# A change to a kernel

A Trainium2 kernel in Tile. Each change is traced through the code before it is run; then its result is given, and at the end why.

## The inputs

The reference program's inputs, by name, type and shape:

~~~text
L0_attn_a_x: float32 [16, 256, 128]
L0_attn_a_Wq: float32 [128, 128]
L0_attn_a_bq: float32 [128]
L0_attn_a_Wk: float32 [128, 128]
L0_attn_a_bk: float32 [128]
L0_attn_a_Wv: float32 [128, 128]
L0_attn_a_bv: float32 [128]
L0_attn_a_Wp: float32 [128, 128]
L0_attn_a_bp: float32 [128]
L0_attn_b_Wq: float32 [128, 128]
L0_attn_b_bq: float32 [128]
L0_attn_b_Wk: float32 [128, 128]
L0_attn_b_bk: float32 [128]
L0_attn_b_Wv: float32 [128, 128]
L0_attn_b_bv: float32 [128]
L0_attn_b_Wo: float32 [128, 128]
L0_attn_b_bo: float32 [128]
L0_attn_b_rel_emb: float32 [257, 8]
L0_ffn_gate_weight: float32 [8, 128]
L0_ffn_w1: float32 [8, 512, 128]
L0_ffn_b1: float32 [8, 512]
L0_ffn_w2: float32 [8, 128, 512]
L0_ffn_b2: float32 [8, 128]
~~~

## The kernel

This version passes the check below. Parts that the changes do not touch are left out, as marked.

~~~python
from contextlib import ExitStack
import numpy as np
import concourse.bass as bass
import concourse.tile as tile
from concourse import mybir
from concourse._compat import with_exitstack
F32 = mybir.dt.float32
I32 = mybir.dt.int32
AF = mybir.ActivationFunctionType
ALU = mybir.AluOpType
AX = mybir.AxisListType
PSUM = bass.MemoryType.PSUM
DRAM = bass.MemoryType.DRAM
P = 128
NB, T, C = 16, 256, 128
NH, DH = 16, 8
NG, NJ = 4, 4
NTILE = NB * T // P
NE, HID = 8, 512
NHC = HID // P
TOPK = 4 * 128 * 6
NLOG = NB * T * NE
NEED = float(NLOG - TOPK + 1)
CH = 512
NCHUNK = NB * T // CH
EARLY = 2 * NE
SCALE = DH**-0.5
EPS = 1e-5
MAXREL = 128
QB = 8
NQB = T // QB
NU = NQB // 4
STRIP = T + (NQB - 1) * QB
CONSTS = {}
def _consts():
    p = np.arange(P)
    parts = {
        "ident": np.eye(P),
        "mask": p[:, None] // DH % DH == np.arange(DH)[None, :],
    }
    at = 0
    for name, a in parts.items():
        CONSTS[name] = (at, at + a.shape[1])
        at += a.shape[1]
    return np.concatenate([a.astype(np.float32) for a in parts.values()], axis=1)
_CONSTS = _consts()
VECS = {
    "a_bq": NG, "a_bk": NG, "a_bv": 1, "b_bq": 1, "b_bk": 1, "b_bv": 1,
    "gw": NE, "b1": NE * NHC, "b2": NE,
}
HEAD = _CONSTS.shape[1] + sum(VECS.values())
@with_exitstack
def hybrid_kernel(ctx: ExitStack, tc: tile.TileContext, io):
    nc = tc.nc
    cpool = ctx.enter_context(tc.tile_pool(name="cpool", bufs=1))
    small = ctx.enter_context(tc.tile_pool(name="small", bufs=4))
    dpool = ctx.enter_context(tc.tile_pool(name="dpool", bufs=2, space=DRAM))
    def load(name, shape, queue, src=None):
        t = cpool.tile(shape, F32, tag=name, name=name)
        queue.dma_start(t, io[name] if src is None else src)
        return t
    xr = io["x"].rearrange("(b t p) c -> b p t c", b=NB, p=P)
    outr = io["out"].rearrange("(b t p) c -> b p t c", b=NB, p=P)
    xs = [load("x0", [P, T // P, C], nc.sync, xr[0])]
    head = load("head", [P, HEAD], nc.scalar)
    a_w = load("a_w", [P, 4, C], nc.sync)
    for b in range(1, NB):
        xs.append(load(f"x{b}", [P, T // P, C], nc.sync, xr[b]))
    a_bp = load("a_bp", [P, C], nc.scalar, io["a_bp"].partition_broadcast(P))
    b_bo = load("b_bo", [P, C], nc.scalar, io["b_bo"].partition_broadcast(P))
    b_w = load("b_w", [P, 4, C], nc.sync)
    w1 = load("w1", [P, NE * HID], nc.sync)
    w2 = load("w2", [P, NE * NHC, C], nc.sync)
    wa = {n: a_w[:, i, :] for i, n in enumerate("qkvp")}
    wb = {n: b_w[:, i, :] for i, n in enumerate("qkvo")}
    def const(name):
        lo, hi = CONSTS[name]
        return head[:, lo:hi]
    at, vecs = _CONSTS.shape[1], {}
    for n, width in VECS.items():
        vecs[n] = head[:, at : at + width]
        at += width
    a_bq, a_bk, a_bv, b_bq, b_bk, b_bv, gw, b1, b2 = (vecs[n] for n in VECS)
    ident = const("ident")
    power = cpool.tile([P, T // P], F32, tag="power", name="power")
    nc.gpsimd.memset(power, -0.5)
    ones = cpool.tile([P, P], F32, tag="ones", name="ones")
    xn2 = [cpool.tile([P, CH], F32, tag=f"xn2_{i}", name=f"xn2_{i}") for i in range(NCHUNK)]
    logits = cpool.tile([P, NTILE, NE], F32, tag="logits", name="logits")
    def evac(dst, src, on_act):
        if on_act:
            nc.scalar.copy(dst, src)
        else:
            nc.vector.tensor_copy(dst, src)
    def normalise(b):
        n = T // P
        stats = small.tile([P, n, 6], F32, tag="stats", name=f"stats{b}")
        mv = small.tile([P, n, 2], F32, tag="mv", name=f"mv{b}")
# ... lines 99 to 101 left out
        ve = small.tile([P, n], F32, tag="ve", name=f"ve{b}")
        rstd = small.tile([P, n], F32, tag="rstd", name=f"rstd{b}")
        nc.gpsimd.tensor_scalar(ve, mv[:, :, 1], EPS, None, ALU.add)
        nc.gpsimd.tensor_tensor(rstd, ve, power, ALU.pow)
        xn = small.tile([P, n, C], F32, tag="xn", name=f"xn{b}")
# ... lines 107 to 112 left out
    def layernorm(b, dst, psum, mb=1):
        xn = normalise(b)
        yield
        yield from channels(xn, dst, psum, mb)
    def channels(xn, dst, psum, mb):
        pt = psum.tile([P, T], F32, tag="m", name="lnT", bufs=mb)
        for t in range(T // P):
            nc.tensor.transpose(pt[:, t * P : (t + 1) * P], xn[:, t, :], ident)
        nc.vector.tensor_copy(dst, pt)
        yield
    def gate_logits(b, psum, mb=1):
        half = b % 2
        dst = xn2[b // 2][:, half * T : (half + 1) * T]
        yield from layernorm(b, dst, psum, mb)
        pl = psum.tile([P, T // P, NE], F32, tag="m", name=f"pl{b}", bufs=mb)
        for t in range(T // P):
            nc.tensor.matmul(
                pl[:, t, :], dst[:, t * P : (t + 1) * P], gw, start=True, stop=True
            )
        nc.vector.tensor_copy(logits[:, b * 2 : b * 2 + 2, :], pl)
        yield
    def attention_a(place, filling):
        with ExitStack() as st:
            wpool = st.enter_context(tc.tile_pool(name="a_w", bufs=1))
            pool = st.enter_context(tc.tile_pool(name="a_2", bufs=2))
            work = st.enter_context(tc.tile_pool(name="a_3", bufs=3))
            psum = st.enter_context(tc.tile_pool(name="a_ps", bufs=1, space=PSUM))
            wT = {}
            for n in "qk":
                wT[n] = wpool.tile([P, NG, NJ, 32], F32, tag=f"w{n}", name=f"w{n}")
                nc.gpsimd.memset(wT[n], 0.0)
            nms = []
            for i in range(4):
                nm = wpool.tile([P, 2, NJ, 32], F32, tag=f"nm{i}", name=f"a_nm{i}")
# ... lines 147 to 149 left out
            for i in range(3):
                va = wpool.tile([P, 2, NH, 32], F32, tag=f"va{i}", name=f"a_va{i}")
# ... lines 152 to 156 left out
            for n in "qkvp":
                w = wa[n]
                alpha = small.tile([P, 1], F32, tag="alpha", name=f"alpha_{n}")
# ... lines 160 to 163 left out
                s = pool.tile([P, C], F32, tag="sgn", name=f"sgn_{n}")
# ... lines 165 to 169 left out
                pt = psum.tile([P, C], F32, tag="m", name=f"wT_{n}", bufs=2)
                nc.tensor.transpose(pt, s, ident)
                if n in "vp":
                    wT[n] = wpool.tile([P, C], F32, tag=f"w{n}", name=f"w{n}")
# ... lines 174 to 180 left out
            bq = wpool.tile([P, NG], F32, tag="bqs", name="bqs")
            nc.vector.tensor_scalar(bq, a_bq, SCALE, None, ALU.mult)
            q, k, va, xnT, qaug, probs, heads, ys, yTs = ({} for _ in range(9))
            def half_bank(name):
                return psum.tile([P, T], F32, tag="m", name=name, bufs=2)
            def channels(b, pt):
                for t in range(2):
                    nc.tensor.transpose(pt[:, t * P : (t + 1) * P], xns[b][:, t, :], ident)
                yield
                xnT[b] = pool.tile([P, T], F32, tag="xnT", name=f"a_xnT{b}")
                nc.vector.tensor_copy(xnT[b], pt)
            def project(b, n, half):
                dst, bias = (q, bq) if n == "q" else (k, a_bk)
                if not half:
                    dst[b] = work.tile([P, NG, T], F32, tag=f"{n}s", name=f"a_{n}s{b}")
                pp = psum.tile([P, 2, T], F32, tag="m", name=f"a_p{n}{b}_{half}", bufs=2)
# ... lines 197 to 208 left out
            def project_v(b):
                pv = psum.tile([P, 2, C], F32, tag="m", name=f"a_pv{b}", bufs=2)
                for t in range(2):
                    nc.tensor.matmul(
                        pv[:, t, :], xnT[b][:, t * P : (t + 1) * P], wT["v"],
                        start=True, stop=True,
                    )
                yield
                va[b] = vas[b % 3]
                nc.scalar.copy(
                    va[b][:, :, :, 0:DH], pv.rearrange("p t (h d) -> p t h d", d=DH)
                )
            def scores(G, j):
                b, g = divmod(G, NG)
                rows = slice(32 * j, 32 * j + 32)
                sc = psum.tile([P, 2, T], F32, tag="s", name=f"a_s{G}_{j}", bufs=3)
                for t in range(2):
                    nc.tensor.matmul(
                        sc[:, t, :], q[b][rows, g, t * P : (t + 1) * P], k[b][rows, g, :],
                        start=True, stop=True,
                    )
                    yield
                nc.vector.tensor_reduce(
                    nms[G % 4][:, :, j, 0:1].rearrange("p t o -> p (t o)"),
                    sc, AX.X, ALU.max, negate=True,
                )
            def maxima(G, pm):
                b, g = divmod(G, NG)
                for t in range(2):
                    nc.tensor.transpose(
                        pm[:, t * P : (t + 1) * P],
                        nms[G % 4][:, t].rearrange("p j e -> p (j e)"), ident,
                    )
                yield
                qaug[G] = work.tile([P, T], F32, tag="qa", name=f"a_qa{G}")
                nc.vector.tensor_tensor(qaug[G], q[b][:, g, :], pm, ALU.add)
            def exponentials(G, j):
                b, g = divmod(G, NG)
                rows = slice(32 * j, 32 * j + 32)
                sc = psum.tile([P, 2, T], F32, tag="t", name=f"a_t{G}_{j}", bufs=3)
# ... lines 249 to 254 left out
                pT = work.tile([P, 2, T], F32, tag="pT", name=f"a_pT{G}_{j}", bufs=14)
                nc.scalar.activation(pT, sc, AF.Exp)
                probs[G, j] = pT
            def values(b, half):
                po = psum.tile([P, 2, T], F32, tag="m", name=f"a_o{b}_{half}", bufs=2)
                for i in range(2):
                    g = 2 * half + i
                    for t in range(2):
                        for j in range(NJ):
                            nc.tensor.matmul(
                                po[32 * j : 32 * j + 32, i, :], va[b][:, t, NJ * g + j, :],
                                probs[b * NG + g, j][:, t, :], start=t == 0, stop=t == 1,
                            )
                if not half:
                    heads[b] = work.tile([P, NG, T], F32, tag="oT", name=f"a_oT{b}")
                nc.scalar.copy(heads[b][:, 2 * half : 2 * half + 2, :], po)
            def tokens(b, t):
                if not t:
                    ys[b] = work.tile([P, 2, NH, DH], F32, tag="y", name=f"a_y{b}")
                po = psum.tile([P, NH, 32], F32, tag="m", name=f"a_oq{b}_{t}", bufs=2)
                for g in range(NG):
                    nc.tensor.transpose(
                        po[:, NJ * g : NJ * g + NJ, :].rearrange("p h e -> p (h e)"),
                        heads[b][:, g, t * P : (t + 1) * P], ident,
                    )
                yield
                rs = small.tile([P, NH], F32, tag="rs", name=f"a_rs{b}_{t}")
                nc.vector.reciprocal(rs, po[:, :, DH])
                nc.vector.tensor_tensor(
                    ys[b][:, t], po[:, :, 0:DH],
                    rs.unsqueeze(2).to_broadcast([P, NH, DH]), ALU.mult,
                )
            def turn_back(b, py):
                for t in range(2):
                    nc.tensor.transpose(
                        py[:, t * P : (t + 1) * P],
                        ys[b][:, t].rearrange("p h d -> p (h d)"), ident,
                    )
                yield
                yTs[b] = work.tile([P, T], F32, tag="yT", name=f"a_yT{b}")
                nc.vector.tensor_scalar(yTs[b], py, a_bv, None, ALU.add)
                nc.gpsimd.tensor_tensor(
                    xs[b], xs[b], a_bp.unsqueeze(1).to_broadcast([P, 2, C]), ALU.add
                )
            def project_out(b, pp):
                for t in range(2):
                    nc.tensor.matmul(
                        pp[:, t * P : (t + 1) * P], yTs[b][:, t * P : (t + 1) * P],
                        wT["p"], start=True, stop=True,
                    )
                yield
                nc.vector.tensor_tensor(
                    xs[b], xs[b], pp.rearrange("p (t c) -> p t c", c=C), ALU.add
                )
                xns[b] = normalise(b)
            def gate_channels(b, pt):
                dst = xn2[b // 2][:, b % 2 * T : (b % 2 + 1) * T]
                for t in range(2):
                    nc.tensor.transpose(pt[:, t * P : (t + 1) * P], xns[b][:, t, :], ident)
                yield
                nc.vector.tensor_copy(dst, pt)
            def gate(b, pl):
                pl = pl[:, 0 : 2 * NE].rearrange("p (t e) -> p t e", e=NE)
                for t in range(2):
                    at = b % 2 * T + t * P
                    nc.tensor.matmul(
                        pl[:, t, :], xn2[b // 2][:, at : at + P], gw, start=True, stop=True
                    )
                yield
                nc.vector.tensor_copy(logits[:, b * 2 : b * 2 + 2, :], pl)
            def together(*parts):
                parts = list(parts)
                while parts:
                    parts = [g for g in parts if next(g, parts) is None]
            def of(b):
                return 0 <= b < NB
# ... lines 331 to 338 left out
            for i in range(NG * (NB + 3)):
                b = i // NG
                for half in range(2):
# ... lines 342 to 352 left out
                    if i >= n + 2 and len(own) < 20:
                        own.append(next(filling))
                    if slot == 1 and of(b - 1):
                        values(b - 1, 0)
                    if slot == 5 and of(b - 1):
                        values(b - 1, 1)
                    if not half:
                        bank = psum.tile([P, 2, T], F32, tag="m", name=f"a_m{i}", bufs=2)
                        parts = []
                        if 1 <= i < n + 1:
                            parts.append(maxima(i - 1, bank[:, 0]))
                        piece, of_batch = (
                            (gate_channels, b - 3), (turn_back, b - 2), (project_out, b - 2),
                            (gate, b - 3),
                        )[slot // 2]
                        if of(of_batch):
                            parts.append(piece(of_batch, bank[:, 1]))
                        together(*parts)
                    if of(b + 1):
# ... lines 372 to 378 left out
                        if slot == 6:
                            together(project_v(b + 1))
                    if slot == 5 and of(b + 2):
                        xns[b + 2] = normalise(b + 2)
                    if slot == 7 and of(b - 1):
                        for t in range(2):
                            together(tokens(b - 1, t))
    def attention_b(outer):
        wpool = outer.enter_context(tc.tile_pool(name="b_w", bufs=1))
        pools = [outer.enter_context(tc.tile_pool(name="b_1", bufs=1))]
        half = T - 1
        ext = wpool.tile([DH, 2 * T - 1], F32, tag="ext", name="ext")
        lo = half - MAXREL
        mid = 2 * MAXREL + 1
        nc.sync.dma_start(ext[:, lo : lo + mid], io["relT"])
        nc.vector.tensor_copy(ext[:, 0:lo], ext[:, lo : lo + 1].to_broadcast([DH, lo]))
        nc.vector.tensor_copy(
            ext[:, lo + mid :],
            ext[:, lo + mid - 1 : lo + mid].to_broadcast([DH, 2 * T - 1 - lo - mid]),
        )
        strip = wpool.tile([P, STRIP], F32, tag="strip", name="strip")
        for i in range(P // DH):
            at = QB - 1 - i % QB
            nc.sync.dma_start(strip[DH * i : DH * (i + 1), :], ext[:, at : at + STRIP])
        vas = []
        for i in range(2):
            va = wpool.tile([P, 2, NH, 32], F32, tag=f"va{i}", name=f"b_va{i}")
            nc.gpsimd.memset(va, 0.0)
            nc.gpsimd.memset(va[:, :, :, DH : DH + 1], 1.0)
            vas.append(va)
        mask = const("mask")
        batch, probs, turned, heads, ys = {}, {}, {}, {}, {}
        def prologue(b):
            xnT = wpool.tile([P, T], F32, tag="xnT", name=f"b_xnT{b}", bufs=2)
            xn = normalise(b)
            yield
            yield from channels(xn, xnT, *banks[-1])
            pool = pools[b % 2]
            pq = banks[-1][0].tile([P, 2, T], F32, tag="m", name=f"b_pqk{b}", bufs=banks[-1][1])
            for i, n in enumerate("qk"):
                nc.tensor.matmul(pq[:, i, :], wb[n], xnT, start=True, stop=True)
            qT = pool.tile([P, QB, NQB], F32, tag="qT", name=f"b_qT{b}")
            qv = qT.rearrange("p q n -> p n q")
            nc.vector.tensor_scalar(
                qv, pq[:, 0, :].rearrange("p (n q) -> p n q", q=QB),
                b_bq, SCALE, ALU.add, ALU.mult,
            )
            kT = pool.tile([P, T], F32, tag="kT", name=f"b_kT{b}")
            nc.scalar.activation(kT, pq[:, 1, :], AF.Identity, bias=b_bk, scale=1.0)
            qs = dpool.tile([P, QB, NQB], F32, tag="qs", name=f"b_qs{b}")
            nc.sync.dma_start(qs, qT)
            z = pool.tile([P, DH, NQB], F32, tag="z", name=f"b_z{b}")
            for r in range(2):
                for q in range(QB):
                    at = 64 * r + DH * q
                    nc.sync.dma_start(
                        z[at : at + DH],
                        qs[64 * r : 64 * r + 64, q].rearrange("(h d) n -> d h n", d=DH),
                    )
            qd = pool.tile([P, NQB, DH, QB], F32, tag="qd", name=f"b_qd{b}")
            qb_ = pool.tile([P, NQB, DH, QB], F32, tag="qb", name=f"b_qb{b}")
            nh = NQB // 2
            full = [P, nh, DH, QB]
            for n in range(0, NQB, nh):
                nc.gpsimd.tensor_tensor(
                    qd[:, n : n + nh],
                    qv[:, n : n + nh].unsqueeze(2).to_broadcast(full),
                    mask.unsqueeze(1).unsqueeze(3).to_broadcast(full),
                    ALU.mult,
                )
            zv = z.rearrange("p h n -> p n h")
            for n in range(0, NQB, nh):
                nc.gpsimd.tensor_tensor(
                    qb_[:, n : n + nh],
                    zv[:, n : n + nh].unsqueeze(3).to_broadcast(full),
                    mask.unsqueeze(1).unsqueeze(1).to_broadcast(full),
                    ALU.mult,
                )
            va = vas[b % 2]
            batch[b] = (qd, qb_, kT, va)
            yield
            pv = banks[-1][0].tile([P, 2, C], F32, tag="m", name=f"b_pv{b}", bufs=banks[-1][1])
            for t in range(2):
                nc.tensor.matmul(
                    pv[:, t, :], xnT[:, t * P : (t + 1) * P], wb["v"],
                    start=True, stop=True,
                )
            nc.scalar.copy(
                va[:, :, :, 0:DH], pv.rearrange("p t (h d) -> p t h d", d=DH)
            )
            yield
        started = []
        def begin(psum):
            def pieces():
                first, second = prologue(0), prologue(1)
                next(first)
                yield
                next(first)
                next(second)
                yield
                next(first)
                yield
                next(first)
                next(second)
                started.append(second)
                yield
            if not begun:
                banks.append((psum, 2))
                begun.append(pieces())
            return begun[0]
        begun, banks = [], []
        def run(place, filling):
            with ExitStack() as st:
                main(st, place, filling)
        def main(st, place, filling):
            pools.append(st.enter_context(tc.tile_pool(name="b_2", bufs=1)))
            pool = st.enter_context(tc.tile_pool(name="b_4", bufs=2))
            work = st.enter_context(tc.tile_pool(name="b_3", bufs=3))
            psum = st.enter_context(tc.tile_pool(name="b_ps", bufs=1, space=PSUM))
            banks.append((psum, 4))
            def scores(U):
                b, i = divmod(U, NU)
                qd, qb_, kT, _ = batch[b]
                sc = [
                    psum.tile([P, 2, T], F32, tag="s", name=f"b_s{U}_{r}", bufs=4)
                    for r in range(2)
                ]
                for u in range(2):
                    for rel in range(2):
                        for r in range(2):
                            rows = slice(64 * r, 64 * r + 64)
                            for c in range(2):
                                n = 4 * i + 2 * u + c
                                u0 = STRIP - T - QB * n
                                nc.tensor.matmul(
                                    sc[r][64 * c : 64 * c + 64, u, :],
                                    (qb_ if rel else qd)[rows, n].rearrange(
                                        "p h q -> p (h q)"
                                    ),
                                    strip[rows, u0 : u0 + T] if rel else kT[rows, :],
                                    start=not rel, stop=bool(rel),
                                )
                probs[U] = []
                for r in range(2):
                    nm = small.tile([P, 2], F32, tag="nm", name=f"b_nm{U}_{r}", bufs=8)
                    nc.vector.tensor_reduce(nm, sc[r], AX.X, ALU.max, negate=True)
                    pr = work.tile([P, 2, T], F32, tag="pr", name=f"b_pr{U}_{r}", bufs=8)
                    for u in range(2):
                        nc.scalar.activation(
                            pr[:, u, :], sc[r][:, u, :], AF.Exp,
                            bias=nm[:, u : u + 1], scale=1.0,
                        )
                    probs[U].append(pr)
            def turn(U, r):
                half, i = divmod(U, NU // 2)
                if i == 0 and r == 0:
                    turned[half] = [
                        pool.tile(
                            [P, 2, NQB // 4, 2, DH, QB], F32, tag=f"pT{k}",
                            name=f"b_pT{half}_{k}",
                        )
                        for k in range(2)
                    ]
                pr = probs[U][r]
                pt = psum.tile([P, 2, 2, P], F32, tag="m", name=f"b_t{U}_{r}", bufs=4)
                for kt in range(2):
                    for u in range(2):
                        nc.tensor.transpose(
                            pt[:, kt, u], pr[:, u, kt * P : (kt + 1) * P], ident
                        )
                evac(
                    turned[half][r][:, :, 2 * i : 2 * i + 2].rearrange(
                        "p k u c h q -> p k u (c h q)"
                    ),
                    pt, on_act=i % 2 == 1,
                )
            def values(b, t):
                va = batch[b][3]
                po = psum.tile([P, NG, P], F32, tag="m", name=f"b_o{b}_{t}", bufs=4)
                for g in range(NG):
                    for kt in range(2):
                        for j in range(NJ):
                            r, h = divmod(NJ * g + j, DH)
                            nc.tensor.matmul(
                                po[32 * j : 32 * j + 32, g, :], va[:, kt, NJ * g + j, :],
                                turned[2 * b + t][r][:, kt, :, :, h].rearrange(
                                    "p u c q -> p (u c) q"
                                ),
                                start=kt == 0, stop=kt == 1,
                            )
                oT = work.tile([P, NG, P], F32, tag="oT", name=f"b_oT{b}_{t}", bufs=2)
                nc.scalar.copy(oT, po)
                heads[b, t] = oT
            def tokens(b, t):
                if t == 0:
                    ys[b] = work.tile([P, 2, NH, DH], F32, tag="y", name=f"b_y{b}", bufs=2)
                po = psum.tile([P, NH, 32], F32, tag="m", name=f"b_oq{b}_{t}", bufs=4)
                for g in range(NG):
                    nc.tensor.transpose(
                        po[:, NJ * g : NJ * g + NJ, :].rearrange("p h e -> p (h e)"),
                        heads[b, t][:, g, :], ident,
                    )
                rs = small.tile([P, NH], F32, tag="rs", name=f"b_rs{b}_{t}")
                nc.vector.reciprocal(rs, po[:, :, DH])
                nc.vector.tensor_tensor(
                    ys[b][:, t], po[:, :, 0:DH],
                    rs.unsqueeze(2).to_broadcast([P, NH, DH]), ALU.mult,
                )
            def epilogue(b):
                nc.gpsimd.tensor_tensor(
                    xs[b], xs[b], b_bo.unsqueeze(1).to_broadcast([P, 2, C]), ALU.add
                )
                py = psum.tile([P, T], F32, tag="m", name=f"b_py{b}", bufs=4)
                for t in range(2):
                    nc.tensor.transpose(
                        py[:, t * P : (t + 1) * P],
                        ys[b][:, t].rearrange("p h d -> p (h d)"), ident,
                    )
                yT = work.tile([P, T], F32, tag="yT", name=f"b_yT{b}", bufs=2)
                nc.vector.tensor_scalar(yT, py, b_bv, None, ALU.add)
                yield
                pp = psum.tile([P, 2, C], F32, tag="m", name=f"b_pp{b}", bufs=4)
                for t in range(2):
                    nc.tensor.matmul(
                        pp[:, t, :], yT[:, t * P : (t + 1) * P], wb["o"],
                        start=True, stop=True,
                    )
                nc.vector.tensor_tensor(xs[b], xs[b], pp, ALU.add)
                gate = gate_logits(b, psum, 4)
                next(gate)
                yield
                yield from gate
            st.enter_context(tc.manual_schedule(engines={mybir.EngineType.PE}))
            def advance(g):
                return g is not None and next(g, g) is None
            ahead = started
            per = NU // 2
            background, own = [], []
            for step in range(per * (NB + 2)):
                b, i = divmod(step, per)
                if step < per * NB:
                    for u in range(2):
                        scores(2 * step + u)
                turning = []
                if 1 <= step <= per * NB:
                    turning = [(2 * step - 2 + u, r) for u in range(2) for r in range(2)]
                for U, r in turning[:2]:
                    turn(U, r)
                background = [g for g in background if advance(g)]
                if ahead and i in (0, 1) and not advance(ahead[0]):
                    ahead.pop(0)
                if i == 1 and 0 <= b - 1 < NB:
                    tokens(b - 1, 1)
                    background.append(epilogue(b - 1))
                if i == 2 and b + 2 < NB:
                    ahead = [prologue(b + 2)]
                    advance(ahead[0])
                if i == 3:
                    if ahead:
                        advance(ahead[0])
                    if b < NB:
                        tokens(b, 0)
                for U, r in turning[2:]:
                    turn(U, r)
                if step >= per * NB:
                    place["h"] = (epool, 5, psum, "s", 4)
                    place["y"] = (psum, "s", 4)
                    place["raw"] = (epool, 4)
                    for _ in range(min(4, 20 - len(own))):
                        own.append(next(filling))
                if i == 0 and 0 <= b - 1 < NB:
                    values(b - 1, 1)
                if i == 2 and b < NB:
                    values(b, 0)
        return begin, run
    def h_unit(place, c, e, k):
        pool, bufs, psum, tag, mb = place["h"]
        ph = psum.tile([P, CH], F32, tag=tag, name=f"ph{c}_{e}_{k}", bufs=mb)
        m = e * NHC + k
        nc.tensor.matmul(ph, w1[:, m * P : (m + 1) * P], xn2[c], start=True, stop=True)
        hT = pool.tile([P, CH], F32, tag="hT", name=f"hT{c}_{e}_{k}", bufs=bufs)
        nc.scalar.activation(
            hT, ph, AF.Gelu_apprx_tanh, bias=b1[:, m : m + 1], scale=1.0
        )
        return hT
    def y_unit(place, c, e, hs):
        psum, tag, mb = place["y"]
        py = psum.tile([P, CH], F32, tag=tag, name=f"py{c}_{e}", bufs=mb)
        for k in range(NHC):
            nc.tensor.matmul(
                py, w2[:, e * NHC + k, :], hs[k], start=k == 0, stop=k == NHC - 1
            )
        return py
    def early(place, raw):
        prev = None
        for i in range(EARLY + 1):
            c, e = divmod(i, NE)
            hs = []
            for k in range(NHC):
                if i < EARLY:
                    hs.append(h_unit(place, c, e, k))
                    yield
                if k == 0 and prev is not None:
                    py = y_unit(place, *prev)
                    pool, bufs = place["raw"]
                    y = pool.tile([P, CH], F32, tag="raw", name=f"raw{i}", bufs=bufs)
                    nc.scalar.activation(
                        y, py, AF.Identity, bias=b2[:, prev[1] : prev[1] + 1], scale=1.0
                    )
                    raw.append(y)
                    yield
            prev = (c, e, hs)
    def experts(last, place, raw, filling, middle):
        with ExitStack() as st:
            hpool = st.enter_context(tc.tile_pool(name="f_h", bufs=1))
            pool = st.enter_context(tc.tile_pool(name="f_2", bufs=2))
            psum = st.enter_context(tc.tile_pool(name="f_ps", bufs=1, space=PSUM))
            lf = logits.rearrange("p t e -> p (t e)")
            kth = []
            def count(threshold, name):
                ge = small.tile([P, NTILE * NE], F32, tag="ge", name=f"ge{name}", bufs=2)
                cnt = small.tile([P, 1], F32, tag="cnt", name=f"cnt{name}")
                nc.vector.tensor_scalar(
                    ge, lf, threshold, 0.0, ALU.is_ge, ALU.add, accum_out=cnt
                )
                pc = psum.tile([P, 1], F32, tag="c", name=f"pc{name}")
                nc.tensor.matmul(pc, ones, cnt, start=True, stop=True)
                return pc
            def search():
                pc = count(0.0, "s")
                f = small.tile([P, 1], I32, tag="f", name="f_s")
                nc.vector.tensor_scalar(f, pc, NEED, -1.0, ALU.is_lt, ALU.mult)
                cand = small.tile([P, 1], I32, tag="cand", name="cand_s")
                nc.vector.tensor_scalar(cand, f, 1 << 30, None, ALU.bitwise_xor)
                yield
                for bit in range(30, -1, -1):
                    pc = count(cand.bitcast(F32), bit)
                    d = small.tile([P, 1], I32, tag="d", name=f"d{bit}")
# ... lines 717 to 719 left out
                    if bit:
                        nxt = small.tile([P, 1], I32, tag="cand", name=f"cand{bit}")
# ... lines 722 to 724 left out
                    new = small.tile([P, 1], I32, tag="f", name=f"f{bit}")
# ... lines 726 to 729 left out
            def broadcast_gates(c, e):
                gb = pool.tile([P, CH], F32, tag="gb", name=f"gb{c}_{e}", bufs=7)
                nc.sync.dma_start(
                    gb.rearrange("p (t k) -> p t k", k=P),
                    gd[c * 4 * NE : (c + 1) * 4 * NE, :]
                    .rearrange("(t e) k -> e t k", e=NE)[e]
                    .partition_broadcast(P),
                )
                return gb
            accs = {}
            def gated(c, e, y, bias):
                gb = broadcast_gates(c, e)
                if e == 0:
                    accs[c] = pool.tile([P, CH], F32, tag="acc", name=f"acc{c}", bufs=2)
                    dst = accs[c]
                else:
                    dst = pool.tile([P, CH], F32, tag="gy", name=f"gy{c}_{e}")
# ... lines 747 to 752 left out
            def residual(c):
                pr = psum.tile([P, 4, C], F32, tag="m", name=f"f_pr{c}", bufs=2)
                for t in range(4):
                    nc.tensor.transpose(pr[:, t, :], accs[c][:, t * P : (t + 1) * P], ident)
                for j in range(2):
                    b = 2 * c + j
                    nc.vector.tensor_tensor(
                        xs[b], xs[b], pr[:, 2 * j : 2 * j + 2, :], ALU.add
                    )
                    if last:
                        nc.sync.dma_start(outr[b], xs[b])
# ... lines 764 to 771 left out
            gates = pool.tile([P, NTILE * NE], F32, tag="gates", name="gates", bufs=1)
# ... lines 773 to 775 left out
            gd = dpool.tile([NTILE * NE, P], F32, tag="gd", name="gd")
            for j in range(2):
                pg = psum.tile([P, P], F32, tag="m", name=f"pg{j}", bufs=2)
                nc.tensor.transpose(pg, gates[:, j * P : (j + 1) * P], ident)
                gT = pool.tile([P, P], F32, tag="gT", name=f"gT{j}")
# ... lines 781 to 804 left out
    epool = ctx.enter_context(tc.tile_pool(name="epool", bufs=1))
    def fill():
        place, raw = {}, []
        return place, raw, early(place, raw)
    ahead = fill()
# ... lines 810 to 813 left out
        ahead = fill()
        run(*ahead[::2])
    experts(True, *ahead, None)
def _spread(v, extra):
    out = np.zeros((NJ, 32, NG), np.float32)
    out[:, 0] = extra
    out[:, 1 : 1 + DH] = v.reshape(NG, NJ, DH).transpose(1, 2, 0)
    return out.reshape(P, NG)
def kernel(**inputs):
# ... lines 823 to 850 left out
    for name, v in arrays.items():
        v = np.ascontiguousarray(v)
        sent[f"in_{name}"] = v
        io[name] = nc.dram_tensor(
            f"in_{name}", v.shape, mybir.dt.from_np(v.dtype), kind="ExternalInput"
        ).ap()
    io["out"] = nc.dram_tensor("out_x", (NB * T, C), F32, kind="ExternalOutput").ap()
# ... lines 858 to 862 left out
~~~

## The check

Each version is built for the chip and then run in the instruction-level simulator with its race detector on. The run must end, and the outputs must be finite and agree with the reference within bounds. A version can fail by a data race, a semaphore race, a deadlock, NaN or inf, wrong values, a read of memory that it has not written, or a refusal by the build. The simulator fills memory that was never written with NaN and refuses most reads of bytes that still belong to an earlier tile. Tile gives a tile its slot at its first write; tiles of one tag take their slots in the order in which the code first writes them, while other ready work may be reordered; a deadlock over slots is found when the kernel is built.

## Change 1, to the kernel above

~~~diff
--- before.py
+++ after.py
@@ -30,13 +30,15 @@
 QB = 8
 NQB = T // QB
 NU = NQB // 4
-STRIP = T + (NQB - 1) * QB
+RB = 4
+NRB = T // RB
+STRIP = T + (NRB - 1) * RB
 CONSTS = {}
 def _consts():
     p = np.arange(P)
     parts = {
         "ident": np.eye(P),
-        "mask": p[:, None] // DH % DH == np.arange(DH)[None, :],
+        "mask": p[:, None] // DH % NJ == np.arange(NJ)[None, :],
     }
     at = 0
     for name, a in parts.items():
@@ -398,7 +400,7 @@
         )
         strip = wpool.tile([P, STRIP], F32, tag="strip", name="strip")
         for i in range(P // DH):
-            at = QB - 1 - i % QB
+            at = RB - 1 - i % RB
             nc.sync.dma_start(strip[DH * i : DH * (i + 1), :], ext[:, at : at + STRIP])
         vas = []
         for i in range(2):
@@ -406,6 +408,11 @@
             nc.gpsimd.memset(va, 0.0)
             nc.gpsimd.memset(va[:, :, :, DH : DH + 1], 1.0)
             vas.append(va)
+        def spread_tile(pool, i):
+            t = pool.tile([P, NQB, 2, NJ, 2, RB], F32, tag="qb", name=f"b_qb{i}")
+            nc.gpsimd.memset(t, 0.0)
+            return t
+        qbs = [spread_tile(wpool, 0)]
         mask = const("mask")
         batch, probs, turned, heads, ys = {}, {}, {}, {}, {}
         def prologue(b):
@@ -417,40 +424,40 @@
             pq = banks[-1][0].tile([P, 2, T], F32, tag="m", name=f"b_pqk{b}", bufs=banks[-1][1])
             for i, n in enumerate("qk"):
                 nc.tensor.matmul(pq[:, i, :], wb[n], xnT, start=True, stop=True)
-            qT = pool.tile([P, QB, NQB], F32, tag="qT", name=f"b_qT{b}")
-            qv = qT.rearrange("p q n -> p n q")
+            qT = pool.tile([P, RB, NRB], F32, tag="qT", name=f"b_qT{b}")
             nc.vector.tensor_scalar(
-                qv, pq[:, 0, :].rearrange("p (n q) -> p n q", q=QB),
+                qT.rearrange("p q n -> p n q"),
+                pq[:, 0, :].rearrange("p (n q) -> p n q", q=RB),
                 b_bq, SCALE, ALU.add, ALU.mult,
             )
             kT = pool.tile([P, T], F32, tag="kT", name=f"b_kT{b}")
             nc.scalar.activation(kT, pq[:, 1, :], AF.Identity, bias=b_bk, scale=1.0)
-            qs = dpool.tile([P, QB, NQB], F32, tag="qs", name=f"b_qs{b}")
+            qs = dpool.tile([P, RB, NRB], F32, tag="qs", name=f"b_qs{b}")
             nc.sync.dma_start(qs, qT)
-            z = pool.tile([P, DH, NQB], F32, tag="z", name=f"b_z{b}")
-            for r in range(2):
-                for q in range(QB):
-                    at = 64 * r + DH * q
+            z = pool.tile([P, NJ, NRB], F32, tag="z", name=f"b_z{b}")
+            for r in range(4):
+                for q in range(RB):
+                    at = 32 * r + DH * q
                     nc.sync.dma_start(
                         z[at : at + DH],
-                        qs[64 * r : 64 * r + 64, q].rearrange("(h d) n -> d h n", d=DH),
-                    )
-            qd = pool.tile([P, NQB, DH, QB], F32, tag="qd", name=f"b_qd{b}")
-            qb_ = pool.tile([P, NQB, DH, QB], F32, tag="qb", name=f"b_qb{b}")
-            nh = NQB // 2
-            full = [P, nh, DH, QB]
-            for n in range(0, NQB, nh):
+                        qs[32 * r : 32 * r + 32, q].rearrange("(h d) n -> d h n", d=DH),
+                    )
+            qd = pool.tile([P, NQB, NJ, 2, RB], F32, tag="qd", name=f"b_qd{b}")
+            qb_ = qbs[b % 2]
+            full = [P, NQB, NJ, RB]
+            for f in range(2):
                 nc.gpsimd.tensor_tensor(
-                    qd[:, n : n + nh],
-                    qv[:, n : n + nh].unsqueeze(2).to_broadcast(full),
+                    qd[:, :, :, f],
+                    qT[:, :, f : NRB : 2].rearrange("p q n -> p n q").unsqueeze(2)
+                    .to_broadcast(full),
                     mask.unsqueeze(1).unsqueeze(3).to_broadcast(full),
                     ALU.mult,
                 )
-            zv = z.rearrange("p h n -> p n h")
-            for n in range(0, NQB, nh):
+            for f in range(2):
                 nc.gpsimd.tensor_tensor(
-                    qb_[:, n : n + nh],
-                    zv[:, n : n + nh].unsqueeze(3).to_broadcast(full),
+                    qb_[:, :, f, :, f],
+                    z[:, :, f : NRB : 2].rearrange("p h n -> p n h").unsqueeze(3)
+                    .to_broadcast(full),
                     mask.unsqueeze(1).unsqueeze(1).to_broadcast(full),
                     ALU.mult,
                 )
@@ -495,84 +502,93 @@
             pool = st.enter_context(tc.tile_pool(name="b_4", bufs=2))
             work = st.enter_context(tc.tile_pool(name="b_3", bufs=3))
             psum = st.enter_context(tc.tile_pool(name="b_ps", bufs=1, space=PSUM))
-            banks.append((psum, 4))
+            banks.append((psum, 3))
+            qbs.append(spread_tile(pools[1], 1))
             def scores(U):
-                b, i = divmod(U, NU)
-                qd, qb_, kT, _ = batch[b]
-                sc = [
-                    psum.tile([P, 2, T], F32, tag="s", name=f"b_s{U}_{r}", bufs=4)
-                    for r in range(2)
-                ]
-                for u in range(2):
-                    for rel in range(2):
-                        for r in range(2):
-                            rows = slice(64 * r, 64 * r + 64)
-                            for c in range(2):
-                                n = 4 * i + 2 * u + c
-                                u0 = STRIP - T - QB * n
-                                nc.tensor.matmul(
-                                    sc[r][64 * c : 64 * c + 64, u, :],
-                                    (qb_ if rel else qd)[rows, n].rearrange(
-                                        "p h q -> p (h q)"
-                                    ),
-                                    strip[rows, u0 : u0 + T] if rel else kT[rows, :],
-                                    start=not rel, stop=bool(rel),
-                                )
-                probs[U] = []
-                for r in range(2):
-                    nm = small.tile([P, 2], F32, tag="nm", name=f"b_nm{U}_{r}", bufs=8)
-                    nc.vector.tensor_reduce(nm, sc[r], AX.X, ALU.max, negate=True)
-                    pr = work.tile([P, 2, T], F32, tag="pr", name=f"b_pr{U}_{r}", bufs=8)
-                    for u in range(2):
+                lanes = []
+                if U < total:
+                    sc[U] = [
+                        psum.tile([P, 2, T], F32, tag="s", name=f"b_s{U}_{k}", bufs=5)
+                        for k in range(2)
+                    ]
+                    lanes += [(U, 0), (U, 1)]
+                if U:
+                    lanes += [(U - 1, 2), (U - 1, 3)]
+                for step in range(3):
+                    for c in range(4):
+                        for unit, r in lanes:
+                            b, i = divmod(unit, NU)
+                            qd, qb_, kT, _ = batch[b]
+                            rows, n = slice(32 * r, 32 * r + 32), 4 * i + c
+                            if step:
+                                stationary = qb_[rows, n, step - 1]
+                                u0 = STRIP - T - RB * (2 * n + step - 1)
+                                moving = strip[rows, u0 : u0 + T]
+                            else:
+                                stationary, moving = qd[rows, n], kT[rows, :]
+                            nc.tensor.matmul(
+                                sc[unit][r % 2][32 * c : 32 * c + 32, r // 2, :],
+                                stationary.rearrange("p h f q -> p (h f q)"), moving,
+                                start=step == 0, stop=step == 2,
+                            )
+                if not U:
+                    return
+                probs[U - 1] = []
+                for k, s in enumerate(sc.pop(U - 1)):
+                    nm = small.tile([P, 2], F32, tag="nm", name=f"b_nm{U}_{k}", bufs=8)
+                    nc.vector.tensor_reduce(nm, s, AX.X, ALU.max, negate=True)
+                    pr = work.tile([P, 2, T], F32, tag="pr", name=f"b_pr{U}_{k}", bufs=8)
+                    for f in range(2):
                         nc.scalar.activation(
-                            pr[:, u, :], sc[r][:, u, :], AF.Exp,
-                            bias=nm[:, u : u + 1], scale=1.0,
+                            pr[:, f, :], s[:, f, :], AF.Exp,
+                            bias=nm[:, f : f + 1], scale=1.0,
                         )
-                    probs[U].append(pr)
-            def turn(U, r):
+                    probs[U - 1].append(pr)
+            def turn(U, k):
                 half, i = divmod(U, NU // 2)
-                if i == 0 and r == 0:
+                if i == 0 and k == 0:
                     turned[half] = [
                         pool.tile(
-                            [P, 2, NQB // 4, 2, DH, QB], F32, tag=f"pT{k}",
-                            name=f"b_pT{half}_{k}",
+                            [P, 2, 2, NU // 2, 4, NJ, QB], F32, tag=f"pT{m}",
+                            name=f"b_pT{half}_{m}",
                         )
-                        for k in range(2)
+                        for m in range(2)
                     ]
-                pr = probs[U][r]
-                pt = psum.tile([P, 2, 2, P], F32, tag="m", name=f"b_t{U}_{r}", bufs=4)
+                pr = probs[U][k]
+                pt = psum.tile([P, 2, 2, P], F32, tag="m", name=f"b_t{U}_{k}", bufs=3)
                 for kt in range(2):
-                    for u in range(2):
+                    for f in range(2):
                         nc.tensor.transpose(
-                            pt[:, kt, u], pr[:, u, kt * P : (kt + 1) * P], ident
+                            pt[:, kt, f], pr[:, f, kt * P : (kt + 1) * P], ident
                         )
                 evac(
-                    turned[half][r][:, :, 2 * i : 2 * i + 2].rearrange(
-                        "p k u c h q -> p k u (c h q)"
-                    ),
-                    pt, on_act=i % 2 == 1,
-                )
-            def values(b, t):
+                    turned[half][k][:, :, :, i].rearrange("p k f c h q -> p (k f) (c h q)"),
+                    pt.rearrange("p k f e -> p (k f) e"),
+                    on_act=k == 1,
+                )
+            def values(b, t, half):
                 va = batch[b][3]
-                po = psum.tile([P, NG, P], F32, tag="m", name=f"b_o{b}_{t}", bufs=4)
-                for g in range(NG):
+                po = psum.tile([P, 2, P], F32, tag="m", name=f"b_o{b}_{t}_{half}", bufs=3)
+                for i in range(2):
+                    g = 2 * half + i
                     for kt in range(2):
                         for j in range(NJ):
-                            r, h = divmod(NJ * g + j, DH)
                             nc.tensor.matmul(
-                                po[32 * j : 32 * j + 32, g, :], va[:, kt, NJ * g + j, :],
-                                turned[2 * b + t][r][:, kt, :, :, h].rearrange(
+                                po[32 * j : 32 * j + 32, i, :], va[:, kt, NJ * g + j, :],
+                                turned[2 * b + t][g % 2][:, kt, g // 2, :, :, j].rearrange(
                                     "p u c q -> p (u c) q"
                                 ),
                                 start=kt == 0, stop=kt == 1,
                             )
-                oT = work.tile([P, NG, P], F32, tag="oT", name=f"b_oT{b}_{t}", bufs=2)
-                nc.scalar.copy(oT, po)
-                heads[b, t] = oT
+                if not half:
+                    heads[b, t] = work.tile(
+                        [P, NG, P], F32, tag="oT", name=f"b_oT{b}_{t}", bufs=2
+                    )
+                nc.scalar.copy(heads[b, t][:, 2 * half : 2 * half + 2], po)
             def tokens(b, t):
                 if t == 0:
                     ys[b] = work.tile([P, 2, NH, DH], F32, tag="y", name=f"b_y{b}", bufs=2)
-                po = psum.tile([P, NH, 32], F32, tag="m", name=f"b_oq{b}_{t}", bufs=4)
+                po = psum.tile([P, NH, 32], F32, tag="m", name=f"b_oq{b}_{t}", bufs=3)
                 for g in range(NG):
                     nc.tensor.transpose(
                         po[:, NJ * g : NJ * g + NJ, :].rearrange("p h e -> p (h e)"),
@@ -584,72 +600,73 @@
                     ys[b][:, t], po[:, :, 0:DH],
                     rs.unsqueeze(2).to_broadcast([P, NH, DH]), ALU.mult,
                 )
-            def epilogue(b):
+            def turn_back(b):
                 nc.gpsimd.tensor_tensor(
                     xs[b], xs[b], b_bo.unsqueeze(1).to_broadcast([P, 2, C]), ALU.add
                 )
-                py = psum.tile([P, T], F32, tag="m", name=f"b_py{b}", bufs=4)
+                py = psum.tile([P, T], F32, tag="m", name=f"b_py{b}", bufs=3)
                 for t in range(2):
                     nc.tensor.transpose(
                         py[:, t * P : (t + 1) * P],
                         ys[b][:, t].rearrange("p h d -> p (h d)"), ident,
                     )
-                yT = work.tile([P, T], F32, tag="yT", name=f"b_yT{b}", bufs=2)
-                nc.vector.tensor_scalar(yT, py, b_bv, None, ALU.add)
-                yield
-                pp = psum.tile([P, 2, C], F32, tag="m", name=f"b_pp{b}", bufs=4)
+                yTs[b] = work.tile([P, T], F32, tag="yT", name=f"b_yT{b}", bufs=2)
+                nc.vector.tensor_scalar(yTs[b], py, b_bv, None, ALU.add)
+            def project_out(b):
+                pp = psum.tile([P, 2, C], F32, tag="m", name=f"b_pp{b}", bufs=3)
                 for t in range(2):
                     nc.tensor.matmul(
-                        pp[:, t, :], yT[:, t * P : (t + 1) * P], wb["o"],
+                        pp[:, t, :], yTs[b][:, t * P : (t + 1) * P], wb["o"],
                         start=True, stop=True,
                     )
                 nc.vector.tensor_tensor(xs[b], xs[b], pp, ALU.add)
-                gate = gate_logits(b, psum, 4)
-                next(gate)
-                yield
-                yield from gate
+                gates[b] = gate_logits(b, psum, 3)
+                next(gates[b])
+            def gate(b):
+                next(gates[b])
+            def ahead(b):
+                next(coming[b])
+            sc, yTs, gates = {}, {}, {}
+            coming = {1: started[0]}
             st.enter_context(tc.manual_schedule(engines={mybir.EngineType.PE}))
-            def advance(g):
-                return g is not None and next(g, g) is None
-            ahead = started
-            per = NU // 2
-            background, own = [], []
-            for step in range(per * (NB + 2)):
-                b, i = divmod(step, per)
-                if step < per * NB:
-                    for u in range(2):
-                        scores(2 * step + u)
-                turning = []
-                if 1 <= step <= per * NB:
-                    turning = [(2 * step - 2 + u, r) for u in range(2) for r in range(2)]
-                for U, r in turning[:2]:
-                    turn(U, r)
-                background = [g for g in background if advance(g)]
-                if ahead and i in (0, 1) and not advance(ahead[0]):
-                    ahead.pop(0)
-                if i == 1 and 0 <= b - 1 < NB:
-                    tokens(b - 1, 1)
-                    background.append(epilogue(b - 1))
-                if i == 2 and b + 2 < NB:
-                    ahead = [prologue(b + 2)]
-                    advance(ahead[0])
-                if i == 3:
-                    if ahead:
-                        advance(ahead[0])
-                    if b < NB:
-                        tokens(b, 0)
-                for U, r in turning[2:]:
-                    turn(U, r)
-                if step >= per * NB:
-                    place["h"] = (epool, 5, psum, "s", 4)
-                    place["y"] = (psum, "s", 4)
+            total = NB * NU
+            table = [
+                [],
+                [(tokens, -1, 0), (gate, -2)],
+                [(ahead, 1)],
+                [],
+                [(gate, -2)],
+                [(tokens, -1, 1), (ahead, 1)],
+                [(turn_back, -1), (ahead, 2)],
+                [(project_out, -1)],
+            ]
+            columns = {0: (-1, 0, 1), 3: (-1, 1, 0), 4: (-1, 1, 1), 7: (0, 0, 0)}
+            own = []
+            for U in range(total + 2 * NU):
+                b, i = divmod(U, NU)
+                if U <= total:
+                    scores(U)
+                if i == 4 and b + 2 < NB:
+                    coming[b + 2] = prologue(b + 2)
+                    next(coming[b + 2])
+                turning = 3 <= U < total + 3
+                others = [e for e in table[i] if 0 <= b + e[1] < NB]
+                others = [e for e in others if e[0] is not ahead or b + e[1] > 0]
+                for k in range(2):
+                    if turning:
+                        turn(U - 3, k)
+                    for f, d, *rest in others[k : k + 1]:
+                        f(b + d, *rest)
+                if U > total:
+                    place["h"] = (epool, 5, psum, "s", 5)
+                    place["y"] = (psum, "s", 5)
                     place["raw"] = (epool, 4)
-                    for _ in range(min(4, 20 - len(own))):
+                    for _ in range(min(3, 20 - len(own))):
                         own.append(next(filling))
-                if i == 0 and 0 <= b - 1 < NB:
-                    values(b - 1, 1)
-                if i == 2 and b < NB:
-                    values(b, 0)
+                if i in columns:
+                    d, *rest = columns[i]
+                    if 0 <= b + d < NB:
+                        values(b + d, *rest)
         return begin, run
     def h_unit(place, c, e, k):
         pool, bufs, psum, tag, mb = place["h"]
~~~

### Trace

1. Hunks in order.
- Constants: `RB = 4`, `NRB = 64`, `STRIP = 256 + 63*4 = 508`; `mask` becomes [128, 4], so `HEAD` shrinks by 4.
- `strip` offset: `at = 3 - i % 4`.
- `spread_tile`: tag "qb", [P, 32, 2, 4, 2, 4], memset to 0; `qbs[0]` in `wpool`, `qbs[1]` in `pools[1]`.
- `prologue`: new shapes for `qT`, `qs`, `z`, `qd`; 16 DMAs; GpSimd writes into `qbs[b % 2]`.
- PSUM: tag "m" 3 bufs, tag "s" 5 bufs.
- `scores`: four 32-row lanes over two units, three steps.
- `turn`, `values`: new `turned` layout; `values` split in halves.
- `epilogue` split into `turn_back`, `project_out`, `gate`; a new table-driven loop.

2. Strip bounds. `ext` has 511 columns; the largest read is 3 + 508 = 511, which fits. `u0 = 252 - 4*(2n + step - 1)` runs from 252 (n=0, step 1) to 0 (n=31, step 2); 252 + 256 = 508. For block m and partition group q, the `ext` column is 252 - 4m + k + 3 - q = 255 + k - (4m + q), the same relative index as before.

3. Space. PSUM: "s" tiles are 512 fp32, one bank, 5 bufs; "m" 3 bufs; 8 banks in total. SBUF per partition: `qb` was 32·8·8·4 = 8 KiB and is 32·2·4·2·4·4 = 8 KiB; `qd` falls from 8 KiB to 4 KiB; `turned` is 2·2·4·4·4·8·4 = 8 KiB against 2·8·2·8·8·4 = 8 KiB. Nothing grows beyond 16 bytes of `strip`.

4. Values of the operands. `qT[p, q, m]` holds token 4m + q. `qd[p, n, h, f, q]` is token 8n + 4f + q, masked by `p // 8 % 4 == h`. `z[32r + 8q + d, h, m]` is head 4r + h, token 4m + q. `qb_[:, n, f, h, f, q']` is `z[h, 2n + f]` masked by q == q'; the entries with unequal f stay at the memset zero and are never rewritten. Step 1 adds the bias to the f=0 columns with block 2n, step 2 to the f=1 columns with block 2n + 1. The arithmetic agrees. All GpSimd operands are in SBUF with three free dims.

5. Can one group's `start` clear another's bits? The Trainium skill, page "PSUM — Partial Sum Buffer", states that a first matmul clears the bits of the whole bank on the quadrants it writes. In `scores(U)`, lanes (U,0) and (U,1) write column half 0 of `sc[U][0]` and `sc[U][1]`; lanes (U-1,2) and (U-1,3) write half 1 of `sc[U-1][0]` and `[1]`. Each bank × quadrant c has one open group per call, and the half-0 groups finish in the previous call. Clearing bits leaves half-0 data intact, so the sums hold. In `values`, the group i=0 ends at kt=1 before i=1 starts.

6. Do two row tiles write one bank together? The same page warns that different row tiles writing one bank × quadrant collide. Within a call the four rows target four banks. Across calls: `sc[U][0]` is written by row tile 0 in call U and by row tile 2 in call U+1. Call U ends with step 2, c=3; call U+1 opens with c=0: (U+1,0), (U+1,1), then (U,2) into `sc[U][0]` quadrant 0. The last row-0 write to quadrant 0 (step 2, c=0) is 18 matmuls earlier; the last row-0 write to that bank (quadrant 3) is 6 earlier. For U ≥ 3 the full-array transposes of `turn` also lie between. For U = 0 there are two lanes, so the distances fall to 10 and 4, with only the Vector/GpSimd work of the loop between. The Trainium skill, page "TensorE: Matmul & The Clock Gate", states that matmuls start and end in program order, but tiles overlap in time. No semaphore is printed between these writes, so a reported conflict is possible here, though not certain.

7. The table, batch by batch, following `others[k : k + 1]`.
- `tokens(b, 0)` at b+1, i=1; `tokens(b, 1)` at b+1, i=5; `turn_back` at i=6; `project_out` at i=7.
- `gate(b)` at b+2, i=1 (channels) and i=4 (logits): two `next` calls after the first, matching the three yields of `gate_logits`. For b=15, U = 137 and 140 lie inside `range(144)`.
- `prologue(b)` has four yields: created and advanced at b-2, i=4; `(ahead, 2)` at i=6; `(ahead, 1)` at b-1, i=2 and i=5. That is four calls. For batch 1, `begin` advanced it twice, and i=2 and i=5 of batch 0 finish it. `batch[b+1]` is set at i=2, before `scores` needs it at i=0 of b+1.

8. Order of `turn` and `values`. `turn(U-3)` needs `probs[U-3]`, made in `scores(U-2)`. `turned[2b]` covers units 8b..8b+3, turned at U = 8b+3..8b+6; `values(b,0,0)` runs at 8b+7 and `values(b,0,1)` at 8b+8. `turned[2b+1]` is complete at 8b+10; its `values` run at 8b+11 and 8b+12. With 2 bufs, `turned[2b+2]` is first written at 8b+11, after the last read of `turned[2b]` at 8b+8. In the transposes, lane r = 2f + k, and `values` reads `[g % 2][:, kt, g // 2]` with g = r; tokens come out as (u c) q = 32u + 8c + q. The indices match.

9. Is `va` overwritten while still needed? `vas` has two tiles. `values(b-1, 1, 1)` at i=4 is the last read of `vas[(b-1) % 2]`; the write for b+1 into the same tile is traced at i=5. The reads precede the write.

10. Is `qbs[(b+1) % 2]` overwritten early? Batch b-1 is last read in `scores(8b)` by lanes (8b-1, 2) and (8b-1, 3), at i=0. The rewrite is traced at i=2. `qd` and `kT` (bufs 1, same parity) are released after the same reads, so the slot wait resolves. `qbs[1]` is appended in `main` before prologue 1 reaches `qbs[b % 2]`.

11. Slot deadlocks. "s": `scores(U)` holds `sc[U-1]` (2) and `sc[U]` (2); with 5 slots one new tile waits on release of `sc[U-2]`, whose exponentials need only earlier PE work. "pr": units U-3..U-1 are live, 6 of 8. `oT` (2 bufs): `heads[b,0]` is first written at 8b+7, while `heads[b-1,0]` and `heads[b-1,1]` were read at 8b+1 and 8b+5. `xn` (4 bufs) has at most two live. `xnT` (2 bufs): b+2 is written at i=6, b+1 was last read at i=5. Filler starts at U=129, after the last `scores`; 15 trips reach 20 items, reading `xn2[0]`, long written. The consumer of `raw` is in left-out lines; its count of 20 is unchanged.

12. Weighing. No out-of-bounds access, stale read, wrong index or slot cycle turned up. The riskiest new access is row tile 2 writing `sc[U-1][r % 2]` after row tile 0 wrote the same bank. The line `lanes += [(U - 1, 2), (U - 1, 3)]` defers it by one call, so the same quadrant is at least ten matmuls apart. A bank conflict report remains the main alternative; the forecast is a pass.

Verdict before the run: it passes the check (chance of passing: 66 in 100).

### Result

The version failed with a data race.

~~~text
PsumBankConflict: PSUM bank conflict (core 0): PE WRITE(b_s0_0_7092) and the earlier PE WRITE(b_s0_0_7092) both use PSUM bank 0, partitions 0-31, and nothing orders them: the earlier instruction is PE instruction #2719 and engine PE is only synchronized with PE instructions through #2702. PSUM collision: two Tensor Engine matmuls from different row tiles (stationary operands at SBUF partitions 0 and 64, tiling mode 32x32) write the same PSUM bank quadrant (partitions 0-31 and 0-31) without ordering. The PE array runs different row tiles of one tiling mode concurrently; on trn2 this is NRT error 1004 (PSUM_COLLISION) at 4 or more fp32 columns per matmul and silently wrong sums at 1-2 columns.
Prior Instruction I-7110 :  PE Matmult wait:S[Pool_49]>=187 out=[dt.float32@b_s0_0_7092_set:[[512, 32], [1, 256]]] in=[dt.float32@strip_4952_set+248:[[508, 32], [1, 256]], dt.float32@b_qb0_4975_set+32:[[2048, 32], [1, 32]]] start_tensor_calc=False stop_tensor_calc=True tile_size=(32, 32) tile_position=(0, 0) 
Current Instruction I-7122 :  PE Matmult out=[dt.float32@b_s0_0_7092_set+256:[[512, 32], [1, 256]]] in=[dt.float32@b_kT0_6824_set+16384:[[256, 32], [1, 256]], dt.float32@b_qd0_6845_set+65536:[[1024, 32], [1, 32]]] start_tensor_calc=True stop_tensor_calc=False tile_size=(32, 32) tile_position=(64, 0) 
~~~

## Trying a fix

Step 6 found this fault: PE #2719, row tile 0's step 2, c=0 write to `b_s0_0` in call 0, against lane (0, 2) at partition 64 in call 1. Evacuating half 0 before the next call puts another engine's wait between these writes.

~~~diff
--- before.py
+++ after.py
@@ -532,17 +532,20 @@
                                 start=step == 0, stop=step == 2,
                             )
-                if not U:
-                    return
-                probs[U - 1] = []
-                for k, s in enumerate(sc.pop(U - 1)):
-                    nm = small.tile([P, 2], F32, tag="nm", name=f"b_nm{U}_{k}", bufs=8)
-                    nc.vector.tensor_reduce(nm, s, AX.X, ALU.max, negate=True)
-                    pr = work.tile([P, 2, T], F32, tag="pr", name=f"b_pr{U}_{k}", bufs=8)
-                    for f in range(2):
-                        nc.scalar.activation(
-                            pr[:, f, :], s[:, f, :], AF.Exp,
-                            bias=nm[:, f : f + 1], scale=1.0,
+                for unit, r in lanes:
+                    f, k = divmod(r, 2)
+                    s = sc[unit][k]
+                    if r == 0:
+                        probs[unit] = []
+                    if f == 0:
+                        pr = work.tile(
+                            [P, 2, T], F32, tag="pr", name=f"b_pr{unit}_{k}", bufs=8
                         )
-                    probs[U - 1].append(pr)
+                        probs[unit].append(pr)
+                    nm = small.tile([P, 1], F32, tag="nm", name=f"b_nm{unit}_{r}", bufs=8)
+                    nc.vector.tensor_reduce(nm, s[:, f, :], AX.X, ALU.max, negate=True)
+                    nc.scalar.activation(
+                        probs[unit][k][:, f, :], s[:, f, :], AF.Exp, bias=nm, scale=1.0
+                    )
+                sc.pop(U - 1, None)
             def turn(U, k):
                 half, i = divmod(U, NU // 2)
~~~

Tile serializes two engines on one bank of a tile, so half 1's first write waits for the reads of half 0, which waited for its matmuls. Both banks and all units are covered. Each half has its own maximum, as before. `pr` now holds units U-3 to U, eight of eight slots; U-4 was turned one trip earlier, so no cycle appears. A second fault hidden by the first remains the main risk. Chance of passing: 83 in 100.

The patched version passed the check.

The pass confirms that reading half 0 between the calls orders the reported pair; the patched version was not run on a chip. The patch cures the fault and keeps four lanes over two units. It gives up the joint reduction of both halves and lets half 1 wait for half 0's reads in every unit, though before the patch the slot wait likely already ordered half 0's writes before half 1's from U=2 on. Step 11's six `pr` tiles become eight.

## Why change 1 failed

The rule comes from the message and from the Trainium skill, page "PSUM — Partial Sum Buffer", which agree: row tiles of one tiling mode that write one bank and quadrant need software ordering, and queue order does not give it. In the kernel before the change, each `sc[r]` had one row tile. The skill page gives error 1004 if such 256-column writes overlap; whether this pair overlaps on a chip is not run.

The trace in hindsight. Step 6 reached the reported pair, and its distances (18 and 6, then 10 and 4) recount correctly, but it left the matter at "possible here, though not certain". Step 12 then closed it with "the same quadrant is at least ten matmuls apart", taking distance in the queue for ordering.

Step 6 also said "only the Vector/GpSimd work of the loop between", which is false. At U=0, `table[0]` is empty, `turning` is false, `columns[0]` points at batch -1, and `if not U: return` skips the reductions, so the loop puts no work between the calls. Step 11 said "one new tile waits on release of `sc[U-2]`" and did not note that U=1 has no such tile: four tiles fit in five slots. The trace named no second fault, and the pass of the patched version showed none.

To carry over. When a change lets two TensorE row tiles of one tiling mode write the same PSUM bank and quadrant, find the wait that orders them on every trip, above all the first trips, where slots are still free and the interleaved work has not begun. A count of matmuls in between is not an ordering.
